# A change to a kernel

A Trainium2 kernel in raw Bass. Each change is traced through the code before it is run; then its result is given, and at the end why.

## The inputs

From the reference program:

~~~python
kernel_name = 'mk_gnn_preln_d4_gnn_r32_31c411'
~~~

The reference program's inputs, by name, type and shape:

~~~text
x: float32 [256, 512]
src: int32 [8192]
dst: int32 [8192]
edge_attr_20: float32 [8192, 20]
edge_attr_3: float32 [8192, 3]
edge_attr_64: float32 [8192, 64]
edge_type_8: int32 [8192]
edge_weight: float32 [8192]
L0_gnn_W: float32 [512, 512]
L0_gnn_b: float32 [512]
L1_gnn_W: float32 [512, 512]
L1_gnn_a_src: float32 [8, 64]
L1_gnn_a_dst: float32 [8, 64]
L1_gnn_et_emb: float32 [8, 8]
L1_gnn_ln_gamma: float32 [512]
L1_gnn_ln_beta: float32 [512]
L2_gnn_W_in2f_s: float32 [128, 128]
L2_gnn_W_in2f_v: float32 [128, 128]
L2_gnn_Wf1: float32 [20, 128]
L2_gnn_bf1: float32 [128]
L2_gnn_Wf2: float32 [128, 768]
L2_gnn_bf2: float32 [768]
L2_gnn_W1_s: float32 [256, 128]
L2_gnn_W1_v: float32 [256, 128]
L2_gnn_W2_s: float32 [128, 128]
L2_gnn_W2_v: float32 [128, 128]
L3_gnn_W1: float32 [1088, 512]
L3_gnn_b1: float32 [512]
L3_gnn_W2: float32 [512, 512]
L3_gnn_b2: float32 [512]
L3_gnn_W3: float32 [1024, 512]
L3_gnn_b3: float32 [512]
L3_gnn_W4: float32 [512, 512]
L3_gnn_b4: float32 [512]
L3_gnn_gamma: float32 [512]
L3_gnn_beta: float32 [512]
~~~

## The kernel

This version passes the check below. Parts that the changes do not touch are left out, as marked.

~~~python
from contextlib import ExitStack
import numpy as np
import concourse.bass as bass
from concourse import mybir
F32 = mybir.dt.float32
F32R = mybir.dt.float32r
BF16 = mybir.dt.bfloat16
I32 = mybir.dt.int32
U8 = mybir.dt.uint8
ALU = mybir.AluOpType
ACT = mybir.ActivationFunctionType
AX = mybir.AxisListType.X
P = 128
N = 256
NH = N // P
E = 8192
C = 512
# ... lines 18 to 22 left out
HD = 8
F = 128
# ... lines 25 to 27 left out
LOG2 = float(np.log(2.0))
Y0 = float(1.0 / np.sqrt(4.0 * np.pi))
Y1 = float(np.sqrt(3.0 / (4.0 * np.pi)))
# ... lines 31 to 40 left out
def gnn_stack(nc, d, out, layers=4):
    with ExitStack() as ctx:
        sems = {}
        def sem(name):
            if name not in sems:
                sems[name] = ctx.enter_context(nc.semaphore(name))
            return sems[name]
        def sb(name, shape, dt=F32):
            return ctx.enter_context(nc.sbuf_tensor(name, shape, dt))
# ... lines 50 to 52 left out
        PS = ctx.enter_context(nc.psum_tensor("PS", [P, 8 * BANK], F32))
        def bank(k, n=1):
            return PS[:, k * BANK:(k + n) * BANK]
# ... lines 56 to 64 left out
        X = sb("X", [P, NH, C])
        Hn = sb("Hn", [P, NH, C])
        WN = sb("WN", [P, KC, C])
        LW = sb("LW", [P, 8, C])
        V = sb("V", [P, 4, C])
# ... lines 70 to 73 left out
        nt = sb("nt", [P, 2, NH, HD])
# ... lines 75 to 82 left out
        TAB = sb("TAB", [P, 2, 2, NH, C], F32R)
        MSG_16 = under("MSG_16", 4 * 1024)
        MSG = sb("MSG", [P, 2, 2, 1024], F32R)
        HT_16 = under("HT_16", 4 * KC * GE)
        HT = sb("HT", [P, 2, 2, KC, GE], F32R)
        WF2_32 = under("WF2_32", 2 * C, F32)
        WF2 = sb("WF2", [P, 2, C], F32R)
        BF2 = sb("BF2", [64, C], F32R)
        W2S_16 = under("W2S_16", 2 * KC * C)
        W2S = sb("W2S", [P, 2, KC, C], F32R)
        B2S = sb("B2S", [64, C], F32R)
        WEA = sb("WEA", [P, 2, C], F32R)
        EA = sb("EA", [P, 2, GE], F32R)
        EB_16 = under("EB_16", 2 * GE)
# ... lines 97 to 105 stand in the diff
        EMB = sb("EMB", [HD, 3, HD], BF16)
        emb = sb("emb", [HD, HD])
        node_row16 = sb("node_row16", [P, N], BF16)
        upper = sb("upper", [P, NQ, HD])
        upper16 = sb("upper16", [P, NQ, HD], BF16)
        Yv = sb("Yv", [P, T, 3])
        fT = LW[0:RBF, 2:4]
        Wf1 = sb("Wf1", [RBF, F])
        bf1 = sb("bf1", [P, 1])
        Win = sb("Win", [P, 2, F])
        W1sv = sb("W1sv", [P, 2, 2, F])
        W2sv = sb("W2sv", [P, 2, F])
        ea_raw = L[:].rearrange("p a b -> p (a b)")
        block = ctx.enter_context(nc.Block())
        def u(off, *shape):
            n = int(np.prod(shape))
            a = U[:, off:off + n]
            if len(shape) == 2:
                a = a.rearrange("p (a b) -> p a b", a=shape[0])
            if len(shape) == 3:
                a = a.rearrange("p (a b c) -> p a b c", a=shape[0], b=shape[1])
            return a
# ... lines 128 to 132 left out
        DT16 = [MSG_16, flat(LW).bitcast(BF16)]
        ST16 = ST_16[:].rearrange("p (s h e) -> p s h e", s=2, h=NH)
# ... lines 135 to 142 left out
        l1_t = u(2056, NH, C)
# ... lines 144 to 148 left out
        d_bits2 = V[:, 3]
        w_bits = u(2048, T * HD)
        g_bits = u(2560, T * HD)
        g16 = u(3072, 256).bitcast(BF16).rearrange("p (t h) -> p t h", t=T)
        w16 = u(3328, 256).bitcast(BF16).rearrange("p (t h) -> p t h", t=T)
        batch = lambda a: a.rearrange("p (k t q h) -> p k t q h", k=2, t=QT, q=NQ)
        masks = [batch(t[:])[:, k] for t in (ST_16, DT_16) for k in range(2)]
        digits = [batch(t)[:, k] for t in (EN_16[:], flat(WN).bitcast(BF16)) for k in range(2)]
        S_a, S_b = u(0, NH, NQ * HD), u(256, NH, NQ * HD)
        l1_m = u(0, 2, C)
        l2_m = u(0, 2, 9, F)
        l2_w = u(2304, 2, 4, F)
# ... lines 161 to 167 stand in the diff
        s2 = u(3072, 2, N)
        agg3 = u(0, NH, C)
        h3T = WF2_32[:].rearrange("p (a b) -> p a b", a=KC)
        r_y, r_v, r_sq = u(3090, T), u(3090 + T, T), u(3090 + 2 * T, T, 3)
        RSQRT = ("n0", "r2", "deg", "n1", "n1o", "n2", "n3", "n3o")
        NORMS = ("n0", "n1", "n2", "n3")
        TURNS = ("n0", "n1", "n2", "n3", "n3a", "n3u")
        LAG = 5
        def l3_tile(g, m):
            n = g * G + m - LAG
            if isinstance(g, int) and not 0 <= n < T:
                return None
# ... lines 180 to 206 left out
        def _(sp):
# ... lines 208 to 210 left out
            load(sp, V[:, 0], row(d["L0_b"]), "L0_b")
# ... lines 212 to 214 left out
            if layers > 1:
                load(sp, V[:, 1], row(d["a_src"]), "l1_vectors")
            if layers > 1:
                load(sp, V[:, 2], row(d["a_dst"]), "l1_vectors")
            if layers > 1:
                load(sp, emb[:], d["emb"], "l1_vectors")
# ... lines 221 to 238 left out
            if layers > 1:
# ... lines 240 to 250 left out
                sp.wait_ge(sem("l1_esd"), 1)
                load(sp, V[:, 1], row(d["L1_gamma"]), "l1_affine")
                load(sp, V[:, 2], row(d["L1_beta"]), "l1_affine")
            if layers > 2:
                sp.wait_ge(sem("rows_cast"), 4)
                sp.wait_ge(sem("l1_mg_ps"), 1)
                load(sp, LW[:, 0], d["Wf2"][:, 0:4 * F], "l2_filter")
                load(sp, LW[0:1, 1], d["bf2"][:, 0:4 * F], "l2_filter")
                load(sp, LW[32:33, 1], d["bf2"][:, 0:4 * F], "l2_filter")
# ... lines 260 to 269 left out
            if layers > 3:
# ... lines 271 to 274 left out
                load(sp, V[:, 0], row(d["L3_b3"]), "l3_vectors")
                load(sp, V[:, 1], row(d["L3_b4"]), "l3_vectors")
                load(sp, V[:, 2], row(d["L3_gamma"]), "l3_vectors")
                load(sp, V[:, 3], row(d["L3_beta"]), "l3_vectors")
# ... lines 279 to 297 left out
                sp.wait_ge(sem("l3_tab_ps"), 2)
# ... lines 299 to 340 left out
        def _(act):
# ... lines 342 to 349 left out
            def transposed(tag, k0, dst):
                for q in range(2):
                    act.wait_ge(sem("turned_ps"), 2 * TURNS.index(tag) + q + 1)
                    act.activation(dst[:, 2 * q:2 * q + 2, :].rearrange("p a b -> p (a b)"), bank(k0 + q),
                                   ACT.Copy).then_inc(sem("turned"), 1)
# ... lines 355 to 358 left out
            for k in range(4):
                act.wait_ge(sem("in_rows"), 16 * (k + 1))
                rows = (dst_row, src_row)[k // 2]
                act.activation(rows[:, (k % 2) * (E // 2):(k % 2 + 1) * (E // 2)],
                               LW[:].rearrange("p a b -> p (a b)").bitcast(I32), ACT.Copy).then_inc(sem("rows_cast"), 1)
            rsqrt_guess("deg", rs[:, 0], rs[:, 1])
            def filt_abs(g):
                act.wait_ge(sem("l2_h_ps"), g + 1)
                if not (isinstance(g, int) and g == 0):
                    act.wait_ge(sem("l2_ssp"), g)
                act.activation(l2_s[0], bank(7), ACT.Abs, bias=bf1[:, 0:1]).then_inc(sem("l2_abs"), 1)
                act.activation(l2_s[1], bank(7), ACT.Relu, bias=bf1[:, 0:1])
            def filt_ln(g):
                act.wait_ge(sem("l2_abs"), g + 1)
                act.activation(l2_s[0], l2_s[0], ACT.Exp, scale=-1.0).then_inc(sem("l2_exp"), 1)
                act.wait_ge(sem("l2_exp"), g + 1)
                act.activation(l2_s[0], l2_s[0], ACT.Ln, bias=1.0).then_inc(sem("l2_ln"), 1)
# ... lines 376 to 381 stand in the diff
                    if free:
                        act.wait_ge(sem("l1_scat"), g * G - G)
                    act.activation(EN[:, b].rearrange("p a b -> p (a b)"),
                                   EN16[:, bass.ds(g * G, G)].rearrange("p a b -> p (a b)"),
                                   ACT.Copy).then_inc(sem("l1_en"), 1)
                def tile(t, q, free):
                    act.wait_ge(sem("l1_msg"), t + 1)
                    if free:
                        act.wait_ge(sem("l1_scat"), t - 1)
                    act.activation(MSG[:, q, 0, 0:C], l1_m[:, q], ACT.Copy).then_inc(sem("l1_hi"), 1)
                def group(i, b, first, last):
                    g = i * 2 + b
# ... lines 394 to 404 left out
                group(NG // 2 - 1, 0, False, False)
                group(NG // 2 - 1, 1, False, True)
                if layers > 2:
                    act.wait_ge(sem("in_l2_weights"), 80)
                    filt_abs(0)
                    filt_ln(0)
                norm("n1o")
            if layers > 2:
                norm("n2")
                for k in range(NH):
                    act.wait_ge(sem("turned_ps"), 2 * TURNS.index("n2") + k + 1)
                    act.activation(hT[:, :, k * P:(k + 1) * P], bank(3 + k).rearrange("p (a b) -> p a b", a=4),
# ... lines 417 to 423 stand in the diff
                    if free:
                        act.wait_ge(sem("l2_msg"), t - 1)
                    act.activation(l2_w[:, q].rearrange("p a b -> p (a b)"), bank(6), ACT.Copy,
                                   scale=ew[:, bass.ds(t, 1)]).then_inc(sem("l2_w"), 1)
                def high(t, q, free):
                    act.wait_ge(sem("l2_msg"), t + 1)
                    act.wait_ge(sem("l2_outer"), t + 1)
                    if free:
                        act.wait_ge(sem("l2_scat"), t - 1)
                    act.activation(MSG[:, q, 0], l2_m[:, q, 0:8].rearrange("p a b -> p (a b)"),
                                   ACT.Copy).then_inc(sem("l2_hi"), 1)
                def outer(t, q, free):
# ... lines 436 to 438 left out
                    for k in range(3):
                        last = act.activation(l2_m[:, q, 2 + k], l2_m[:, q, 8], ACT.Copy,
# ... lines 441 to 451 left out
                        high(t, j % 2, not (start and j < 2))
                        if j == 0 and not end:
                            filt_abs(g + 1)
                        if j == 1 and not end:
                            filt_ln(g + 1)
                act.wait_ge(sem("in_l2_weights"), 80)
                weights(0, 0, False)
                group(0, 0, True, False)
                group(0, 1, False, False)
                with act.Fori(1, NG // 2 - 1) as i:
                    group(i, 0, False, False)
# ... lines 463 to 468 stand in the diff
                chain(act.activation(s2[:, 0], s2[:, 0], ACT.Exp, scale=-1.0))
                act.activation(s2[:, 0], s2[:, 0], ACT.Ln, bias=1.0).then_inc(sem("l2_S_ln"), 1)
# ... lines 471 to 476 stand in the diff
                    if kind == "b" and isinstance(n, int) and n >= T - G:
                        act.wait_ge(sem("l3a_lo"), T)
                    elif not (isinstance(n, int) and n < ring):
                        act.wait_ge(sem(f"l3{kind}_lo"), n + 1 - ring)
                    act.activation(l3_scratch(kind, n, j), l3_bank(kind, n, j), ACT.Exp).then_inc(sem(f"l3{kind}_exp"), 1)
                def square(kind, n, j):
                    act.wait_ge(sem(f"l3{kind}_min"), n + 1)
                    act.activation(l3_scratch(kind, n, j), l3_scratch(kind, n, j), ACT.Square,
                                   bias=1.0).then_inc(sem(f"l3{kind}_sq"), 1)
                def log(kind, n, j):
                    act.wait_ge(sem(f"l3{kind}_sq"), n + 1)
# ... lines 488 to 493 left out
                fl = lambda a: a.rearrange("p a b -> p (a b)")
# ... lines 495 to 521 left out
        def _(pe):
# ... lines 523 to 557 left out
            for h in range(NH):
                for k in range(NH):
                    m = pe.matmul(bank(h), adjT[:, k, h * P:(h + 1) * P], hW[:, k, :], start=k == 0, stop=k == NH - 1)
            m.then_inc(sem("l0_ps"), 1)
            def hidden(g, b, free):
                pe.wait_ge(sem(f"in_rbf{b}"), (g - b) * 8 + 16)
                if free:
                    pe.wait_ge(sem("l2_ssp"), g)
                pe.matmul(bank(7), Wf1[:], fT[:, b], start=True, stop=True).then_inc(sem("l2_h_ps"), 1)
            if layers > 1:
                transpose_nodes("n1", Hn, 3)
                pe.wait_ge(sem("turned"), 2 * TURNS.index("n1") + 2)
# ... lines 570 to 575 stand in the diff
                for c in range(NCH):
                    pe.wait_ge(sem("l1a_onehots"), c + 1)
# ... lines 578 to 587 stand in the diff
                def sums(k):
                    for q in range(NB):
                        pe.wait_ge(sem("l1b_digits"), k * NB + q + 1)
                        for j in range(QT):
                            t = q * QT + j
                            for h in range(NH):
                                m = pe.matmul(bank(h)[:, 0:NQ * HD], EN16[:, t, h * P:(h + 1) * P],
                                              fl(digits[q][:, j]), start=t == 0, stop=t == T - 1)
                        m.then_inc(sem("l1b_sum"), 1)
                def to_edges(out, table):
                    for t in range(T):
                        for h in range(NH):
                            m = pe.matmul(out(t), DT16[h][:, t * P:(t + 1) * P], table[:, h], start=h == 0, stop=h == 1)
# ... lines 601 to 606 left out
                pe.wait_ge(sem("l1_mx"), 1)
                to_edges(lambda t: spot(3, t), MX[:].rearrange("p n a b -> p n (a b)")).then_inc(sem("l1_mg_ps"), 1)
                pe.wait_ge(sem("l1_p24"), 1)
                for t in range(T):
                    for h in range(NH):
                        m = pe.matmul(bank(2 + h)[:, 0:3 * HD], EN16[:, t, h * P:(h + 1) * P], fl(P24[:, t]),
                                      start=t == 0, stop=t == T - 1)
                m.then_inc(sem("l1_den"), 1)
                def gather(t, b, j, free):
                    if free:
                        pe.wait_ge(sem("l1_msg"), t - 1)
                    for h in range(NH):
                        m = both(bank(4 + j % 2), ST[:, b, h, j * P:(j + 1) * P], TAB[:, 0, 0, h], TAB[:, 0, 1, h],
# ... lines 620 to 654 left out
            if layers > 2:
                pe.wait_ge(sem("h_ready"), NORMS.index("n2") + 1)
                for h in range(NH):
                    for k in range(4):
                        src = Hn[:, h, 0:F] if k == 0 else Hn[:, h, F + k - 1:C:3]
# ... lines 660 to 662 left out
                for h in range(NH):
                    pe.wait_ge(sem("turned"), 2 * TURNS.index("n2") + h + 1)
                    for k in range(4):
                        m = pe.matmul(bank(5 + h)[:, k * F:(k + 1) * F], hT[:, k, h * P:(h + 1) * P],
                                      Win[:, min(k, 1)], start=True, stop=True)
                    m.then_inc(sem("l2_tab_ps"), 1)
                def gather(t, b, j, free):
                    if free:
                        pe.wait_ge(sem("l2_msg"), t - 1)
                    for h in range(NH):
                        m = both(bank(4 + j % 2), DT[:, b, h, j * P:(j + 1) * P], TAB[:, 0, 0, h], TAB[:, 0, 1, h],
                                 h == 0, h == 1)
                    m.then_inc(sem("l2_g_ps"), 1)
                def weights(t, b, j, free):
# ... lines 677 to 682 left out
                    pe.matmul(bank(6), ones[:], BF2[:], start=False, stop=True).then_inc(sem("l2_w_ps"), 1)
# ... lines 684 to 715 left out
                gather(0, 0, 0, False)
                group(0, 0, True, False)
                group(0, 1, False, False)
                with pe.Fori(1, NG // 2 - 1) as i:
                    group(i, 0, False, False)
                    group(i, 1, False, False)
                group(NG // 2 - 1, 0, False, False)
                group(NG // 2 - 1, 1, False, True)
                scatter(T - 1, NG - 1, 1, G - 1, False, True)
                for h in range(NH):
                    pe.wait_ge(sem("l2_agg"), h + 1)
                    for k in range(8):
# ... lines 728 to 738 stand in the diff
                                      start=k == 0, stop=k == 1)
                m.then_inc(sem("l2_V_ps"), 1)
                pe.wait_ge(sem("l2_SV"), 1)
                pe.wait_ge(sem("in_l2_weights"), 80)
                for h in range(NH):
                    for k in range(4):
                        m = pe.matmul(bank(h)[:, k * F:(k + 1) * F], SV[:, k, h * P:(h + 1) * P],
                                      W2sv[:, min(k, 1)], start=True, stop=True)
                m.then_inc(sem("l2_ps"), 1)
            if layers > 3:
                transpose_nodes("n3", Hn, 3)
                pe.wait_ge(sem("turned"), 2 * TURNS.index("n3") + 2)
                pe.wait_ge(sem("in_L3_W1ab"), 16)
                node_mm(5, h3T, LW).then_inc(sem("l3_tab_ps"), 1)
                node_mm(1, h3T, LW, w0=KC).then_inc(sem("l3_tab_ps"), 1)
                def edge_in(g, b, m):
# ... lines 755 to 760 left out
                    for w, oh in enumerate((ST, DT)):
                        for h in range(NH):
                            for part in range(2):
                                pe.matmul(bank(m), TAB[:, w, part, h, s], oh[:, b, h], start=w + h + part == 0,
                                          stop=False)
                    pe.matmul(bank(m), WEA[:, 0, s], EA[:, b], start=False, stop=False)
                    pe.matmul(bank(m), WEA[:, 1, s], EB[:, b], start=False, stop=True).then_inc(sem("l3a_ps"), 1)
                def edge_hid(n, b, j):
# ... lines 769 to 779 left out
                    pe.matmul(o, ones[:], B2S[:], start=False, stop=True).then_inc(sem("l3b_ps"), 1)
# ... lines 781 to 841 left out
        def _(dve):
            chain = Chain(dve, "dve_chain")
            tt, ts, stt, cp = dve.tensor_tensor, dve.tensor_scalar, dve.scalar_tensor_tensor, dve.tensor_copy
            def split(hi, lo, src):
                chain(cp(hi, src))
                return tt(lo, src, f(hi), ALU.subtract)
            def newton(y, v, t):
                chain(tt(t, y, y, ALU.mult))
                chain(tt(t, t, v, ALU.mult))
                chain(ts(t, t, -0.5, 1.5, ALU.mult, ALU.add))
                chain(tt(y, y, t, ALU.mult))
            def moments(tag, src, counted=False):
# ... lines 854 to 860 left out
                ts(rs[:, 0], mv[:, :, 1], LN_EPS, None, ALU.add).then_inc(sem("rsqrt_v"), 1)
                dve.wait_ge(sem("rsqrt_y"), RSQRT.index(tag) + 1)
                newton(rs[:, 1], rs[:, 0], rs[:, 2])
            def relu_norm(tag):
                moments(tag, X)
                for h in range(NH):
                    last = ts(Hn[:, h], X[:, h], mv[:, h, 0:1], rs[:, 1, h:h + 1], ALU.subtract, ALU.mult)
                chain(last)
                ts(Hn[:], Hn[:], 0.0, None, ALU.max).then_inc(sem("h_ready"), 1)
            def affine_norm(tag, src, gamma, beta, counted=False):
                moments(tag, src, counted)
                for h in range(NH):
                    last = stt(src[:, h], src[:, h], mv[:, h, 0:1], gamma, ALU.subtract, ALU.mult)
                chain(last)
                for h in range(NH):
                    last = stt(src[:, h], src[:, h], rs[:, 1, h:h + 1], beta, ALU.mult, ALU.add)
                chain(last)
                return tt(X[:], X[:], src, ALU.add)
            def onehot_T(dst, row_, b, g):
                for h in range(NH):
                    last = ts(dst[:, b, h], row_[:, bass.ds(g * GE, GE)], node_col[:, h:h + 1], None, ALU.is_equal)
                return last
            def onehot_E(col, b, g, tiles=range(G)):
                for j in tiles:
                    last = ts(EN[:, b, j], node_row[:], col[:, bass.ds(g * G + j, 1)], None, ALU.is_equal)
                return last
            dve.wait_ge(sem("iotas"), 3)
            chain(cp(node_row16[:], node_row[:]))
            chain(cp(upper16[:], upper[:]))
# ... lines 890 to 897 stand in the diff
            dve.wait_ge(sem("in_x"), 16)
            relu_norm("n0")
            if layers > 2:
                dve.wait_ge(sem("in_ea3"), 16)
                chain(tt(r_sq, Yv[:], Yv[:], ALU.mult))
                dve.tensor_reduce(r_v, r_sq, AX, ALU.add).then_inc(sem("rsqrt_v"), 1)
            def onehots0(i, k):
                for j in range(G):
                    t = i * G + j
                    tile = bass.ds(t + k * (T // 2), 1)
                    ts(EN16[:, tile].rearrange("p a b -> p (a b)"), node_row16[:], dst_col[:, tile], None, ALU.is_equal)
                    last = ts(SN16[k][:, bass.ds(t, 1)].rearrange("p a b -> p (a b)"), node_row16[:], src_col[:, tile],
                              None, ALU.is_equal)
                last.then_inc(sem("l0_onehots"), 1)
# ... lines 912 to 917 stand in the diff
                last = tt(hW[:, h], bank(5 + h), V[:, 0], ALU.add)
            chain(last)
            if layers > 2:
                dve.wait_ge(sem("rsqrt_y"), RSQRT.index("r2") + 1)
                newton(r_y, r_v, r_sq.rearrange("p a b -> p (a b)")[:, 0:T])
                chain(ts(r_y, r_y, Y1, None, ALU.mult))
                chain(tt(Yv[:], Yv[:], r_y.unsqueeze(2).to_broadcast([P, T, 3]), ALU.mult))
            dve.wait_ge(sem("l0_count"), 1)
            for h in range(NH):
                chain(ts(adjT[:, h], bank(h)[:, 0:N], 1.0, None, ALU.min))
            for h in range(NH):
                s = slice(h * P, (h + 1) * P)
                last = tt(adjT[:, h, s], adjT[:, h, s], ident[:], ALU.max)
            last.then_inc(sem("l0_adj"), 1)
            dve.wait_ge(sem("l0_deg"), 1)
            cp(rs[:, 0], bank(2)[:, 0:NH]).then_inc(sem("rsqrt_v"), 1)
            dve.wait_ge(sem("rsqrt_y"), RSQRT.index("deg") + 1)
            newton(rs[:, 1], rs[:, 0], rs[:, 2])
            chain(cp(dis, rs[:, 1]))
            for h in range(NH):
                last = ts(hW[:, h], hW[:, h], dis[:, h:h + 1], None, ALU.mult)
            last.then_inc(sem("l0_hW"), 1)
            dve.wait_ge(sem("l0_ps"), 1)
            for h in range(NH):
                last = stt(X[:, h], bank(h), dis[:, h:h + 1], X[:, h], ALU.mult, ALU.add)
            chain(last)
            dve.wait_ge(sem("dve_chain"), chain.n)
            done = ts(rs[:, 3], rs[:, 0], 0.0, None, ALU.mult)
            done.then_inc(sem("x_done"), 1)
            dve.wait_ge(sem("x_done"), 1)
            def filt(g, b):
                dve.wait_ge(sem("l2_ln"), g + 1)
                stt(l2_s[2], l2_s[1], -LOG2, l2_s[0], ALU.add, ALU.add).then_inc(sem("l2_ssp"), 1)
                dve.wait_ge(sem("l2_ssp"), g + 1)
                cp(HT[:, b, 0, 0], l2_s[2]).then_inc(sem("l2_hid_hi"), 1)
                dve.wait_ge(sem("l2_hid_hi"), g + 1)
                tt(HT[:, b, 1, 0], l2_s[2], f(HT[:, b, 0, 0]), ALU.subtract).then_inc(sem("l2_hid"), 1)
            if layers > 1:
                relu_norm("n1")
                dve.wait_ge(sem("rows_cast"), 4)
                for h in range(NH):
# ... lines 959 to 980 stand in the diff
                        dve.wait_ge(sem("l1a_ps"), c - 1)
                    for h in range(NH):
                        ts(ST16[:, b, h], src_row[:, bass.ds(c * CE, CE)], node_col[:, h:h + 1], None, ALU.is_equal)
                    dve.wait_ge(sem(f"in_type{b}"), i * 16 + 16)
                    ts(T8[:, b], typ[:, b], node_col[0:HD, 0:1], None, ALU.is_equal).then_inc(sem("l1a_onehots"), 1)
                onehots1(0, 0, False)
                onehots1(0, 1, False)
                with dve.Fori(1, NCH // 2) as i:
                    onehots1(i, 0, True)
                    onehots1(i, 1, True)
                def gathered(k):
# ... lines 992 to 995 left out
                chain(dve.tensor_reduce(L[:], gathered(0), AX, ALU.add))
                chain(dve.tensor_reduce(l1_em, gathered(4), AX, ALU.add))
                chain(stt(L[:], L[:], 0.2, L[:], ALU.mult, ALU.max))
                chain(stt(L[:], l1_em, 1.0, L[:], ALU.add, ALU.mult))
                chain(tt(L[:], L[:], ew[:].unsqueeze(2).to_broadcast([P, T, HD]), ALU.mult))
                chain(ts(v_bits, L[:].rearrange("p a b -> p (a b)"), 0.0, None, ALU.max))
                fl = lambda a: a.rearrange("p a b -> p (a b)")
                vi, wi, gi = (a.bitcast(I32) for a in (v_bits, w_bits, g_bits))
                di = [d_bits.bitcast(I32), d_bits2.bitcast(I32)]
                def halves(k):
# ... lines 1006 to 1009 left out
                    cp(fl(g16), gi)
                    chain(ts(wi, wi, 27, 1 << 23, ALU.logical_shift_left, ALU.bitwise_or))
                def columns():
                    for q in range(NB):
                        g = g16[:, q * QT:(q + 1) * QT].unsqueeze(2).to_broadcast([P, QT, NQ, HD])
                        last = tt(masks[q], g, upper16[:].unsqueeze(1).to_broadcast([P, QT, NQ, HD]), ALU.is_equal)
# ... lines 1016 to 1018 left out
                for k in range(NDIG):
                    w = w_bits.rearrange("p (a b) -> p a b", a=T)
                    if k:
                        dve.wait_ge(sem("l1b_match"), k)
                        if k == 1:
                            chain(tt(fl(active), di[0], bank(2), ALU.is_equal))
                        else:
                            chain(tt(g_bits, di[(k - 1) % 2], bank(2), ALU.is_equal))
                            chain(tt(fl(active), fl(active), g_bits, ALU.mult))
                        chain(tt(w16, w, active, ALU.mult))
                    else:
                        chain(cp(w16, w))
                    for q in range(NB):
                        tt(digits[q], masks[q], w16[:, q * QT:(q + 1) * QT].unsqueeze(2).to_broadcast(
                            [P, QT, NQ, HD]), ALU.mult).then_inc(sem("l1b_digits"), 1)
# ... lines 1034 to 1036 left out
                    dve.wait_ge(sem("l1b_sum"), (k + 1) * NB)
                    sums = bank(0, 2).rearrange("p (n w) -> p n w", n=NH)[:, :, 0:NQ * HD]
                    ts(S_a.bitcast(I32), sums.bitcast(I32), 27, None, ALU.logical_shift_right)
                    chain(stt(S_b, sums, 0.0, upper[:].rearrange("p a b -> p (a b)").unsqueeze(1).to_broadcast(
                        [P, NH, NQ * HD]), ALU.is_gt, ALU.mult))
                    chain(tt(S_b, S_b, S_a.bitcast(I32), ALU.add))
                    chain(dve.tensor_reduce(dig[:, k], S_b.rearrange("p n (q h) -> p n h q", q=NQ), AX, ALU.max))
                    chain(ts(dig[:, k], dig[:, k], -1.0, 0.0, ALU.add, ALU.max))
                    if k + 1 < NDIG:
                        cp(dig16[:], dig[:, k]).then_inc(sem("l1b_dig"), 1)
                        columns()
                chain(cp(digI[:], dig[:]))
# ... lines 1049 to 1055 stand in the diff
                dve.wait_ge(sem("l1_p"), 1)
                split3(lambda k: P24[:, :, k], L[:], active).then_inc(sem("l1_p24"), 1)
                def message(t, b, j, wait):
                    q = j % 2
                    dve.wait_ge(sem("l1_hs_ps"), t + 1)
                    if wait:
                        dve.wait_ge(sem("l1_lo"), t - 1)
                    p = L[:, bass.ds(t, 1)].rearrange("p a b -> p (a b)").unsqueeze(2).to_broadcast([P, HD, C // HD])
                    tt(l1_m[:, q].rearrange("p (a b) -> p a b", a=HD), bank(4 + q).rearrange("p (a b) -> p a b", a=HD),
                       p, ALU.mult).then_inc(sem("l1_msg"), 1)
                def low(t, q):
                    dve.wait_ge(sem("l1_hi"), t + 1)
                    tt(MSG[:, q, 1, 0:C], l1_m[:, q], f(MSG[:, q, 0, 0:C]), ALU.subtract).then_inc(sem("l1_lo"), 1)
# ... lines 1069 to 1084 left out
                if layers > 2:
                    dve.wait_ge(sem("in_l2_filter"), 48)
                    split(WF2[:, 0], WF2[:, 1], LW[:, 0])
                    chain(cp(BF2[0:1], LW[0:1, 1]))
                    chain(cp(BF2[32:33], LW[32:33, 1]))
                    tt(BF2[32:33], LW[32:33, 1], f(BF2[32:33]), ALU.subtract).then_inc(sem("l2_wsplit"), 1)
# ... lines 1091 to 1093 left out
                for h in range(NH):
                    chain(dve.tensor_reduce(nt[:, 0, h], bank(2 + h)[:, 0:3 * HD].rearrange("p (w h) -> p h w", w=3),
                                            AX, ALU.add))
                    chain(ts(nt[:, 0, h], nt[:, 0, h], 1e-10, None, ALU.add))
                    chain(dve.reciprocal(nt[:, 0, h], nt[:, 0, h]))
                    chain(tt(l1_t[:, h].rearrange("p (a b) -> p a b", a=HD), bank(h).rearrange("p (a b) -> p a b", a=HD),
                             nt[:, 0, h].unsqueeze(2).to_broadcast([P, HD, C // HD]), ALU.mult))
                chain(tt(l1_t, l1_t, Hn[:], ALU.add))
                dve.wait_ge(sem("in_l1_affine"), 32)
                affine_norm("n1o", l1_t, V[:, 1], V[:, 2]).then_inc(sem("x_done"), 1)
                dve.wait_ge(sem("x_done"), 2)
                ts(rs[:, 3], rs[:, 0], 0.0, None, ALU.mult).then_inc(sem("l1_out"), 1)
            if layers > 2:
# ... lines 1107 to 1113 stand in the diff
                    x = bank(4 + q).rearrange("p (a b) -> p a b", a=4)
                    y = Yv[:, bass.ds(t, 1), :].rearrange("p a b -> p (a b)")
                    dve.wait_ge(sem("l2_g_ps"), t + 1)
                    if wait:
                        dve.wait_ge(sem("l2_lo"), t - 1)
                    ts(m[:, 1], x[:, 1], y[:, 0:1], None, ALU.mult).then_inc(sem("l2_dot"), 1)
                    dve.wait_ge(sem("l2_w"), t + 1)
                    tt(m[:, 0:9:8], x[:, 0:1].to_broadcast([P, 2, F]), w[:, 0:3:2], ALU.mult).then_inc(sem("l2_sW"), 1)
                    dve.wait_ge(sem("l2_dot"), t * 3 + 1)
                    stt(m[:, 1], x[:, 2], y[:, 1:2], m[:, 1], ALU.mult, ALU.add).then_inc(sem("l2_dot"), 1)
                    tt(m[:, 5:8], x[:, 1:4], w[:, 3:4].to_broadcast([P, 3, F]), ALU.mult)
                    dve.wait_ge(sem("l2_dot"), t * 3 + 2)
                    stt(m[:, 1], x[:, 3], y[:, 2:3], m[:, 1], ALU.mult, ALU.add).then_inc(sem("l2_dot"), 1)
                    dve.wait_ge(sem("l2_dot"), t * 3 + 3)
                    tt(m[:, 1], m[:, 1], w[:, 1], ALU.mult).then_inc(sem("l2_msg"), 1)
                def low(t, q):
                    dve.wait_ge(sem("l2_hi"), t + 1)
                    tt(MSG[:, q, 1], l2_m[:, q, 0:8].rearrange("p a b -> p (a b)"), f(MSG[:, q, 0]),
                       ALU.subtract).then_inc(sem("l2_lo"), 1)
# ... lines 1133 to 1143 left out
                group(0, 1, False, False)
                with dve.Fori(1, NG // 2 - 1) as i:
                    group(i, 0, False, False)
                    group(i, 1, False, False)
                group(NG // 2 - 1, 0, False, False)
                group(NG // 2 - 1, 1, False, True)
                low(T - 1, 1)
                dve.wait_ge(sem("l2_scat"), T)
                c = 1.0 / float(np.sqrt(2 * F))
                for h in range(NH):
                    a = bank(2 * h, 2).rearrange("p (a b) -> p a b", a=8)
                    for k0, k1, scale in ((0, 1, c * Y0), (1, 2, c / float(np.sqrt(3.0))), (2, 5, c), (5, 8, c * Y0)):
# ... lines 1156 to 1162 stand in the diff
                dve.wait_ge(sem("l2_S_ln"), 1)
                stt(SV[:, 0], s2[:, 1], -LOG2, s2[:, 0], ALU.add, ALU.add).then_inc(sem("l2_SV"), 1)
                dve.wait_ge(sem("l2_ps"), 1)
                c = 1.0 / float(np.sqrt(F))
                for h in range(NH):
                    a = bank(h).rearrange("p (a b) -> p a b", a=4)
                    stt(X[:, h, 0:F], a[:, 0], c, X[:, h, 0:F], ALU.mult, ALU.add)
                    xv = X[:, h, F:C].rearrange("p (f i) -> p i f", i=3)
                    last = stt(xv, a[:, 1:4], c, xv, ALU.mult, ALU.add)
                last.then_inc(sem("x_done"), 1)
                dve.wait_ge(sem("x_done"), 3)
                ts(rs[:, 3], rs[:, 0], 0.0, None, ALU.mult).then_inc(sem("l2_out"), 1)
            if layers > 3:
                relu_norm("n3")
                dve.wait_ge(sem("in_L3_W2"), 16)
                split(W2S[:, 0], W2S[:, 1], WN[:]).then_inc(sem("l3_w2split"), 1)
                dve.wait_ge(sem("in_l3_edge_weights"), 96)
                raw = u(0, 3, C)
                chain(cp(WEA[:, 0], raw[:, 0]))
                chain(tt(WEA[0:64, 1], raw[0:64, 0], f(WEA[0:64, 0]), ALU.subtract))
                chain(cp(WEA[64:65, 1], raw[64:65, 1]))
                chain(cp(WEA[96:97, 1], raw[96:97, 1]))
                chain(tt(WEA[96:97, 1], raw[96:97, 1], f(WEA[96:97, 1]), ALU.subtract))
                chain(cp(B2S[0:1], raw[0:1, 2]))
                chain(cp(B2S[32:33], raw[32:33, 2]))
                chain(tt(B2S[32:33], raw[32:33, 2], f(B2S[32:33]), ALU.subtract))
                def features(g, b):
                    dve.wait_ge(sem("in_ea"), g * 32 + 32)
                    cp(EA[:, b], ea_raw).then_inc(sem("l3_ea_hi"), 1)
                    dve.wait_ge(sem("l3_ea_hi"), g + 1)
                    tt(EA[64:P, b], ea_raw[64:P], f(EA[64:P, b]), ALU.subtract)
                    cp(EB[0:64, b], ea_raw[0:64]).then_inc(sem("l3_ea"), 1)
                def onehots(g, b, wait):
                    if wait:
                        dve.wait_ge(sem("l3a_ps"), g * G - G)
                    features(g, b)
                    onehot_T(ST, src_row, b, g)
                def onehots_D(g, b):
                    onehot_T(DT, dst_row, b, g).then_inc(sem("l3_onehots"), 1)
                def onehots_E(g, b, wait):
                    if wait:
                        dve.wait_ge(sem("l3_scat"), g * G - G)
                    onehot_E(dst_col, b, g).then_inc(sem("l3_en"), 1)
# ... lines 1206 to 1214 stand in the diff
                    dve.wait_ge(sem(f"l3{kind}_exp"), n + 1)
                    ts(buf, buf, CLAMP, None, ALU.min).then_inc(sem(f"l3{kind}_min"), 1)
                def mish(kind, n, j):
                    buf, x = l3_scratch(kind, n, j), l3_bank(kind, n, j)
                    dve.wait_ge(sem(f"l3{kind}_q"), n + 1)
                    stt(buf, buf, 1.0, x, ALU.subtract, ALU.mult, reverse0=True).then_inc(sem(f"l3{kind}_y"), 1)
                def parts(kind, n, j, p):
                    early = isinstance(n, int)
                    if kind == "a":
                        buf, used = l3_scratch(kind, n, j), "l3b_ps"
                        hi, lo = HT[:, p, 0, j], HT[:, p, 1, j]
                        count = None if early and n < 2 * G else n - j - G
# ... lines 1227 to 1234 left out
                    cp(hi, buf).then_inc(sem(f"l3{kind}_hi"), 1)
                    dve.wait_ge(sem(f"l3{kind}_hi"), n + 1)
                    tt(lo, buf, f(hi), ALU.subtract).then_inc(sem(f"l3{kind}_lo"), 1)
                fl = lambda a: a.rearrange("p a b -> p (a b)")
# ... lines 1239 to 1276 left out
                for h in range(NH):
                    last = cp(agg3[:, h], bank(6 + h))
                last.then_inc(sem("l3_agg"), 1)
                dve.wait_ge(sem("in_l3_vectors"), 64)
                for h in range(NH):
                    tt(Hn[:, h], Hn[:, h], V[:, 1], ALU.add)
                def bias(h):
                    dve.wait_ge(sem("l3_u_ps"), h + 1)
                    tt(UA[0][:, h], bank(4 + h), V[:, 0], ALU.add).then_inc(sem("l3_u_in"), 1)
# ... lines 1286 to 1288 left out
                def mish_u(h):
                    dve.wait_ge(sem("l3_u_q"), h + 1)
                    stt(UA[0][:, h], UA[1][:, h], 1.0, UA[0][:, h], ALU.subtract, ALU.mult,
                        reverse0=True).then_inc(sem("l3_u"), 1)
                def turned_u(h):
                    dve.wait_ge(sem("turned_ps"), 2 * TURNS.index("n3u") + h + 1)
                    cp(hT[:, :, h * P:(h + 1) * P], bank(h).rearrange("p (a b) -> p a b", a=KC)).then_inc(sem("turned"), 1)
# ... lines 1296 to 1303 left out
                for h in range(NH):
                    dve.wait_ge(sem("l3_out_ps"), h + 1)
                    chain(tt(UA[1][:, h], bank(2 + h), Hn[:, h], ALU.add))
                    last = dve.bn_stats(stats[:, h], UA[1][:, h])
                chain(last)
                affine_norm("n3o", UA[1], V[:, 2], V[:, 3], counted=True).then_inc(sem("x_done"), 1)
_INS = {
    "x": lambda a: a["x"].reshape(NH, P, C).transpose(1, 0, 2),
    "idx_cols": lambda a: np.stack([a["src"].reshape(T, P).T, a["dst"].reshape(T, P).T], 1),
    "idx_rows": lambda a: np.stack([a["src"], a["dst"]]),
    "type_rows": lambda a: np.broadcast_to(a["edge_type_8"], (HD, E)),
# ... lines 1315 to 1323 left out
    "emb": lambda a: a["L1_gnn_et_emb"],
    "L1_gamma": lambda a: a["L1_gnn_ln_gamma"],
    "L1_beta": lambda a: a["L1_gnn_ln_beta"],
    "Win": lambda a: np.stack([a["L2_gnn_W_in2f_s"], a["L2_gnn_W_in2f_v"]], 1),
    "Wf1": lambda a: a["L2_gnn_Wf1"],
    "bf1": lambda a: a["L2_gnn_bf1"].reshape(F, 1),
    "Wf2": lambda a: a["L2_gnn_Wf2"].reshape(F, 3, F, 2).transpose(0, 1, 3, 2).reshape(F, 6 * F),
    "bf2": lambda a: a["L2_gnn_bf2"].reshape(3, F, 2).transpose(0, 2, 1).reshape(1, 6 * F),
    "W1sv": lambda a: np.stack([a["L2_gnn_W1_s"], a["L2_gnn_W1_v"]]).reshape(2, F, 2, F).transpose(1, 0, 2, 3),
    "W2sv": lambda a: np.stack([a["L2_gnn_W2_s"], a["L2_gnn_W2_v"]], 1),
# ... lines 1334 to 1345 left out
def kernel(**inputs):
# ... lines 1347 to 1349 left out
    given = {k: np.asarray(v) for k, v in inputs.items()}
    arrays, aps = {}, {}
    for name, layout in _INS.items():
        a = np.ascontiguousarray(layout(given))
# ... lines 1354 to 1358 left out
    return np.ascontiguousarray(r.results[0]["out_x"].transpose(1, 0, 2).reshape(N, C))
~~~

## The check

Each version is built for the chip and then run in the instruction-level simulator with its race detector on. The run must end, and the outputs must be finite and agree with the reference within bounds. A version can fail by a data race, a semaphore race, a deadlock, NaN or inf, wrong values, a read of memory that it has not written, or a refusal by the build. The simulator fills memory that was never written with NaN and refuses most reads of bytes that still belong to an earlier tile.

## Change 1, to the kernel above

~~~diff
--- before.py
+++ after.py
@@ -97,9 +97,9 @@
         EB = sb("EB", [P, 2, GE], F32R)
         ones = sb("ones", [64, P], F32R)
         L = sb("L", [P, T, HD])
-        NT = sb("NT", [P, 2, NH, 3, HD], BF16)
+        NT = sb("NT", [P, 2 * NH, 3, HD], BF16)
         MX = sb("MX", [P, NH, 3, HD], BF16)
-        part = sb("part", [P, NH * HD])
+        part = sb("part", [P, 2 * NH * HD])
         dig = sb("dig", [P, NDIG, NH, HD])
         digI = sb("digI", [P, NDIG, NH, HD], I32)
         dig16 = sb("dig16", [P, NH, HD], BF16)
@@ -161,7 +161,6 @@
         l2_s = [WN[:, k, :] for k in range(4)]
         UA = [u(0, 2, C), u(1024, 2, C)]
         l3_buf = {"a": [u(m * GE, GE) for m in range(G)], "b": [u(2048 + k * C, C) for k in range(2)]}
-        l2_tab = [u(0, NH, C)[:, h] for h in range(NH)]
         l2_agg = u(0, NH, 8, F)
         aggT = WN[:].rearrange("p a b -> p (a b)").rearrange("p (a b) -> p a b", a=8)
         SV = u(2048, 4, N)
@@ -376,6 +375,9 @@
             if layers > 1:
                 norm("n1")
                 transposed("n1", 3, hT)
+                act.wait_ge(sem("l1_h_ps"), 1)
+                for h in range(NH):
+                    act.activation(TAB[:, 0, 0, h], bank(5 + h), ACT.Copy).then_inc(sem("l1_tab_hi"), 1)
                 act.wait_ge(sem("l1_shift"), 1)
                 act.activation(L[:], L[:], ACT.Exp).then_inc(sem("l1_p"), 1)
                 def onehots_E(g, b, free):
@@ -417,7 +419,7 @@
                                    ACT.Copy).then_inc(sem("turned"), 1)
                 for k in range(NH):
                     act.wait_ge(sem("l2_tab_ps"), k + 1)
-                    act.activation(l2_tab[k], bank(5 + k), ACT.Copy,
+                    act.activation(TAB[:, 0, 0, k], bank(5 + k), ACT.Copy,
                                    scale=float(1.0 / np.sqrt(F))).then_inc(sem("l2_tab"), 1)
                 def weights(t, q, free):
                     act.wait_ge(sem("l2_w_ps"), t + 1)
@@ -463,6 +465,10 @@
                     group(i, 1, False, False)
                 group(NG // 2 - 1, 0, False, False)
                 group(NG // 2 - 1, 1, False, True)
+                act.wait_ge(sem("l2_aggT_ps"), 1)
+                for k in (0, 3):
+                    act.activation(aggT[:, 2 * k:2 * k + 2].rearrange("p a b -> p (a b)"), bank(4 + k),
+                                   ACT.Copy).then_inc(sem("l2_aggT_act"), 1)
                 act.wait_ge(sem("l2_S_ps"), 1)
                 chain(act.activation(s2[:, 0], bank(4)[:, 0:N], ACT.Abs))
                 act.activation(s2[:, 1], bank(4)[:, 0:N], ACT.Relu)
@@ -471,6 +477,10 @@
             if layers > 3:
                 norm("n3")
                 transposed("n3", 3, h3T)
+                for w in range(2):
+                    act.wait_ge(sem("l3_tab_ps"), w + 1)
+                    for h in range(NH):
+                        act.activation(TAB[:, w, 0, h], bank((5, 1)[w] + h), ACT.Copy).then_inc(sem("l3_tab_hi"), 1)
                 def start(kind, n, j):
                     act.wait_ge(sem(f"l3{kind}_ps"), n + 1)
                     ring = G if kind == "a" else 2
@@ -570,6 +580,7 @@
                 pe.wait_ge(sem("in_L1_W"), 16)
                 node_mm(5, hT, WN).then_inc(sem("l1_h_ps"), 1)
                 pe.wait_ge(sem("l1_esd"), 1)
+                pe.wait_ge(sem("l1_tab"), 1)
                 def spot(k, t):
                     return PS[:, k * BANK + t * PART:k * BANK + t * PART + 3 * HD]
                 fl = lambda a: a.rearrange("p a b -> p (a b)")
@@ -578,10 +589,10 @@
                     for j in range(CE // P):
                         t = c * (CE // P) + j
                         for h in range(NH):
-                            pe.matmul(spot(0, t), ST16[:, c % 2, h, j * P:(j + 1) * P], fl(NT[:, 0, h]),
+                            pe.matmul(spot(0, t), ST16[:, c % 2, h, j * P:(j + 1) * P], fl(NT[:, h]),
                                       start=h == 0, stop=False)
                         for h in range(NH):
-                            pe.matmul(spot(0, t), DT16[h][:, t * P:(t + 1) * P], fl(NT[:, 1, h]),
+                            pe.matmul(spot(0, t), DT16[h][:, t * P:(t + 1) * P], fl(NT[:, NH + h]),
                                       start=False, stop=h == 1)
                         m = pe.matmul(spot(4, t), T8[:, c % 2, j * P:(j + 1) * P], fl(EMB[:]), start=True, stop=True)
                     m.then_inc(sem("l1a_ps"), 1)
@@ -728,11 +739,13 @@
                         m = pe.transpose(bank(4 + k // 2)[:, (k % 2) * N + h * P:(k % 2) * N + h * P + P],
                                          l2_agg[:, h, k], ident[:])
                 m.then_inc(sem("l2_aggT_ps"), 1)
-                pe.wait_ge(sem("l2_aggT"), 1)
+                pe.wait_ge(sem("l2_aggT_act"), 1)
                 pe.wait_ge(sem("in_l2_weights"), 80)
                 for k in range(2):
                     m = pe.matmul(bank(4)[:, 0:N], W1sv[:, 0, k], aggT[:, k], start=k == 0, stop=k == 1)
                 m.then_inc(sem("l2_S_ps"), 1)
+                pe.wait_ge(sem("l2_aggT_act"), 2)
+                pe.wait_ge(sem("l2_aggT"), 1)
                 for c in range(3):
                     for k in range(2):
                         m = pe.matmul(bank(5 + c)[:, 0:N], W1sv[:, 1, k], aggT[:, 2 + 3 * k + c],
@@ -890,8 +903,6 @@
             chain(ts(upper[:], upper[:], float(NQ), 1.0, ALU.mult, ALU.add))
             chain(ts(ident[:], node_row[:, 0:P], node_col[:, 0:1], None, ALU.is_equal))
             chain(dve.memset(one_col[:], 1.0))
-            for a, v in ((ones, 1.0), (BF2, 0.0), (B2S, 0.0), (WEA, 0.0), (EB, 1.0)):
-                chain(dve.memset(f(a[:]), v))
             dve.wait_ge(sem("in_idx"), 16)
             chain(cp(src_col[:], idx_raw[:, 0]))
             chain(cp(dst_col[:], idx_raw[:, 1]))
@@ -912,6 +923,8 @@
             for k in range(2):
                 with dve.Fori(0, NG // 2) as i:
                     onehots0(i, k)
+            for a, v in ((ones, 1.0), (BF2, 0.0), (B2S, 0.0), (WEA, 0.0), (EB, 1.0)):
+                chain(dve.memset(f(a[:]), v))
             dve.wait_ge(sem("l0_hW_ps"), 1)
             dve.wait_ge(sem("in_L0_b"), 16)
             for h in range(NH):
@@ -959,22 +972,30 @@
                     for c in range(E // 2048):
                         e = slice(c * 2048, (c + 1) * 2048)
                         ts(DT16[h][:, e], dst_row[:, e], node_col[:, h:h + 1], None, ALU.is_equal)
+                dve.wait_ge(sem("in_l1_vectors"), 48)
+                chain(cp(EMB[:, 0], emb[:]))
+                chain(tt(part[0:HD, 0:HD], emb[:], EMB[:, 0], ALU.subtract))
+                chain(cp(EMB[:, 1], part[0:HD, 0:HD]))
+                chain(tt(part[0:HD, 0:HD], part[0:HD, 0:HD], EMB[:, 1], ALU.subtract))
+                chain(cp(EMB[:, 2], part[0:HD, 0:HD]))
                 dve.wait_ge(sem("l1_h_ps"), 1)
-                dve.wait_ge(sem("in_l1_vectors"), 48)
-                for h in range(NH):
-                    split(TAB[:, 0, 0, h], TAB[:, 0, 1, h], bank(5 + h))
+                for h in range(NH):
+                    dve.wait_ge(sem("l1_tab_hi"), h + 1)
                     for w in range(2):
-                        chain(tt(l1_t[:, h], bank(5 + h), V[:, 1 + w], ALU.mult))
-                        chain(dve.tensor_reduce(nt[:, w, h], l1_t[:, h].rearrange("p (a b) -> p a b", a=HD), AX, ALU.add))
+                        last = tt(l1_t[:, w], bank(5 + h), V[:, 1 + w], ALU.mult)
+                    chain(last)
+                    chain(dve.tensor_reduce(nt[:, :, h], l1_t.rearrange("p n (a b) -> p n a b", a=HD), AX, ALU.add))
                 def split3(dst, src, rest):
                     chain(cp(dst(0), src))
                     chain(tt(rest, src, dst(0), ALU.subtract))
                     chain(cp(dst(1), rest))
                     chain(tt(rest, rest, dst(1), ALU.subtract))
                     return cp(dst(2), rest)
-                for w in range(2):
-                    chain(split3(lambda k: NT[:, w, :, k], nt[:, w], part[:].rearrange("p (a b) -> p a b", a=NH)))
-                split3(lambda k: EMB[:, k], emb[:], part[0:HD, 0:HD]).then_inc(sem("l1_esd"), 1)
+                split3(lambda k: NT[:, :, k], nt[:].rearrange("p a b c -> p (a b) c"),
+                       part[:].rearrange("p (a b) -> p a b", b=HD)).then_inc(sem("l1_esd"), 1)
+                for h in range(NH):
+                    last = tt(TAB[:, 0, 1, h], bank(5 + h), f(TAB[:, 0, 0, h]), ALU.subtract)
+                last.then_inc(sem("l1_tab"), 1)
                 def onehots1(i, b, wait):
                     c = i * 2 + b
                     if wait:
@@ -1049,7 +1070,7 @@
                 for k in range(1, NDIG):
                     chain(stt(digI[:, 0], digI[:, 0], DIGIT, digI[:, k], ALU.logical_shift_left, ALU.bitwise_or))
                 split3(lambda k: MX[:, :, k], f(digI[:, 0]),
-                       part[:].rearrange("p (a b) -> p a b", a=NH)).then_inc(sem("l1_mx"), 1)
+                       part[:, 0:NH * HD].rearrange("p (a b) -> p a b", a=NH)).then_inc(sem("l1_mx"), 1)
                 dve.wait_ge(sem("l1_mg_ps"), 1)
                 chain(dve.tensor_reduce(active, gathered(3), AX, ALU.add))
                 tt(L[:], L[:], active, ALU.subtract).then_inc(sem("l1_shift"), 1)
@@ -1107,7 +1128,8 @@
                 relu_norm("n2")
                 for h in range(NH):
                     dve.wait_ge(sem("l2_tab"), h + 1)
-                    last = split(TAB[:, 0, 0, h], TAB[:, 0, 1, h], l2_tab[h])
+                    last = stt(TAB[:, 0, 1, h], bank(5 + h), float(1.0 / np.sqrt(F)), f(TAB[:, 0, 0, h]),
+                               ALU.mult, ALU.subtract)
                 last.then_inc(sem("l2_ready"), 1)
                 def message(t, q, wait):
                     m, w = l2_m[:, q], l2_w[:, q]
@@ -1156,7 +1178,7 @@
                         last = ts(l2_agg[:, h, k0:k1], a[:, k0:k1], scale, None, ALU.mult)
                     last.then_inc(sem("l2_agg"), 1)
                 dve.wait_ge(sem("l2_aggT_ps"), 1)
-                cp(aggT.rearrange("p a b -> p (a b)"), bank(4, 4)).then_inc(sem("l2_aggT"), 1)
+                cp(aggT[:, 2:6].rearrange("p a b -> p (a b)"), bank(5, 2)).then_inc(sem("l2_aggT"), 1)
                 dve.wait_ge(sem("l2_V_ps"), 1)
                 for k in range(3):
                     cp(SV[:, 1 + k], bank(5 + k)[:, 0:N])
@@ -1206,9 +1228,9 @@
                 onehots(0, 0, False)
                 onehots_D(0, 0)
                 for w in range(2):
-                    dve.wait_ge(sem("l3_tab_ps"), w + 1)
                     for h in range(NH):
-                        last = split(TAB[:, w, 0, h], TAB[:, w, 1, h], bank((5, 1)[w] + h))
+                        dve.wait_ge(sem("l3_tab_hi"), w * NH + h + 1)
+                        last = tt(TAB[:, w, 1, h], bank((5, 1)[w] + h), f(TAB[:, w, 0, h]), ALU.subtract)
                 last.then_inc(sem("l3_ready"), 1)
                 def clamp(kind, n, j):
                     buf = l3_scratch(kind, n, j)
~~~

### Trace

1. Hunks in order.
 - `NT` becomes `[P, 2*NH, 3, HD]` with the same bytes; `part` grows from 16 to 32 floats.
 - The view `l2_tab` in `U` goes.
 - ACT, layer 1: copies banks 5 and 6 to `TAB[:, 0, 0, h]`, counts `l1_tab_hi`.
 - ACT, layer 2: the scaled copy goes to `TAB[:, 0, 0, k]`.
 - ACT: copies banks 4 and 7 to `aggT`, counts `l2_aggT_act`.
 - ACT, layer 3: copies banks 5, 6, 1, 2 to `TAB[:, w, 0, h]`, counts `l3_tab_hi`.
 - PE: adds `l1_tab`, new `NT` indices, `l2_aggT_act` at 1 and at 2, and a later `l2_aggT`.
 - DVE: five memsets move behind the layer 0 one-hots.
 - DVE, layer 1: `EMB` first, a two-plane reduce, one `split3` for `NT`, then the low tables.
 - DVE: `MX` slice, layer 2 `stt`, half-size `aggT` copy, layer 3 low tables.

2. `NT` and `part`. `nt[:].rearrange("p a b c -> p (a b) c")` is [P, 4, 8]; `part` with b=8 is [P, 4, 8]; `NT[:, :, k]` is [P, 4, 8]. Row w*2+h holds vector w, half h. PE reads `NT[:, h]` for sources and `NT[:, NH + h]` for destinations, so w=0 and w=1 land as before. The `MX` call takes `part[:, 0:16]` as [P, 2, 8]. Growth is 64 bytes. Shapes agree.

3. Layer 1 reduction. For h=0, two `tt` write `l1_t[:, 0]` and `l1_t[:, 1]`; `chain(last)` sits on the second. Can the reduce see the first incomplete? The Trainium skill, on PSUM, states that VectorE's queue is strict FIFO, and the counted instruction is the later of two equal-sized ones. The reduce turns [P, 2, 8, 64] into [P, 2, 8], matching `nt[:, :, 0]`. It is chained, so h=1 may overwrite `l1_t`. `V[:, 1]` and `V[:, 2]` come under `in_l1_vectors` 48, now awaited earlier.

4. `sp` reloads `V[:, 1]` after `l1_esd`. That increment now sits on the last `cp` of the `NT` split, which follows all chained reductions and therefore every read of `V`. `EMB`, which PE reads too, is finished by a `chain` before it. No gap for the reload.

5. Layer 1 banks. ACT and DVE both work on banks 5 and 6. At h=0 DVE waits `l1_tab_hi` ≥ 1, when ACT has left bank 5 and may be in bank 6; at h=1 it waits ≥ 2, when ACT has left bank 6. The low loop reads banks 5 and 6 after both counts. Two engines never share a bank.

6. Does PE overwrite bank 5 or 6 before the low loop has read them? `l1_esd` is now raised before that loop, and `spot(4, t)` starts at bank 4 and advances by `PART`. The added `pe.wait_ge(sem("l1_tab"), 1)` stands before the first `spot` matmul, and `l1_tab` is raised by the h=1 subtraction, the last read of bank 6. This wait also gives PE the high tables, since DVE had `l1_tab_hi` 2 first.

7. Could the early ACT write to `TAB` hit a reader? It comes after `l1_h_ps`, the same PE event that formerly gated DVE's write. The DVE one-hots for `DT16` may run meanwhile, but they read `dst_row`, which layer 3 still needs as data, so it cannot share `TAB` bytes. `MSG_16` and `LW`, their outputs, are other tensors.

8. ACT progress in layer 1: it now blocks on `l1_h_ps`, which PE gives after `turned` and `in_L1_W`; the two `turned` increments come from `transposed("n1", 3, hT)` just above. DVE's `l1_tab_hi` wait follows. No cycle.

9. Memsets. `ones`, `BF2`, `B2S`, `WEA`, `EB` are read in layers 2 and 3. `BF2` rows are written after `in_l2_filter`, and `WEA`, `B2S` rows in layer 3, all later on DVE and after chained memsets. `EB` has a name beneath it, `EB_16`. Could a layer 0 operand live there? An `SN16[k]` holds 32 tiles of 256 bf16, 16 KiB, while `EB` is 2*GE words per partition. With GE = G*P and the l3 buffers (`u(m * GE, GE)` for G of them, then 2048), GE is 512, so `EB` is 4 KiB and too small. `T8` is written in layer 1, after the memsets. The tenant of `EB_16` itself is in left-out lines; nothing printed puts a live layer 0 value there.

10. Layer 2 table. ACT writes hi = bank(5+k)*s with `l2_tab`; DVE computes `bank(5 + h)` * s minus hi, one PSUM and one SBUF input, which the Trainium skill permits on PSUM. DVE now reads banks 5 and 6 itself. At h=0 ACT may be in bank 6, not 5. PE's later users are `gather` (banks 4, 5) and `weights` (bank 6). The gather needs low `TAB`, completed by `l2_ready`, and `gather(0, 0, 0, False)` is printed before the groups. The lines with the `l2_ready` wait and the first `weights` are left out; no printed line puts a bank 6 write ahead of it.

11. ACT writes `TAB[:, 0, 0, 0]` after `l2_tab_ps` 1 while PE may still do h=1 from `hT`. Before, DVE wrote the same bytes after `l2_tab`, itself gated by the same `l2_tab_ps` 1, so the write has the same PE event before it. Layer 1 gathers of `TAB` precede on PE's ordered queue. Closed.

12. `aggT`. Transposes fill bank 4+k//2. ACT moves bank 4 to slots 0:2 and bank 7 to 6:8; DVE moves banks 5, 6 to 2:6, 1024 elements each side. PE waits `l2_aggT_act` 1 before matmuls into bank 4 reading slots 0 and 1; ACT is then in bank 7, DVE in 5 or 6. Matmuls into 5, 6, 7 follow count 2 and `l2_aggT` 1, and their slots 2+3k+c run 2..7. Both increments are ACT's, in order, so the wait at 1 has one meaning. The overwritten `l2_s[0]` was last read by DVE under `l2_ssp`, before `l2_agg` and hence before `l2_aggT_ps`.

13. Layer 3. Counts w*2+h+1 run 1, 2, 3, 4 for banks 5, 6, 1, 2, matching ACT's order. PE may write banks 1, 2 while ACT reads 5, 6; ACT waits `l3_tab_ps` 2 for the former. DVE follows one bank behind. The dropped `l3_tab_ps` wait on DVE is carried through ACT. `edge_in` reads low `TAB`, finished only at `l3_ready`. ACT's `start` comes after its copies, and DVE's earlier `features` need only loads, so neither blocks the other.

14. Values: hi is F32R written by ACT as `MSG` already is, and lo subtracts that stored hi, so any difference in rounding is taken up. Every suspicion on printed lines closed. The riskiest new access is DVE's late read of banks 5 and 6 in layer 1, covered by `pe.wait_ge(sem("l1_tab"), 1)`; the remaining doubt is the unprinted first bank 6 write in layer 2. The forecast is a pass.

Verdict before the run: it passes the check (chance of passing: 86 in 100).

### Result

The version passed the check.

## Why change 1 passed

A near version failed with a data race:

~~~text
PsumBankConflict: PSUM bank conflict (core 0): Activation READ(PS) and the earlier DVE READ(PS) both use PSUM bank 5, partitions 0-31, and nothing orders them: the earlier instruction is DVE instruction #203 and engine Activation is only synchronized with DVE instructions through #189.
Prior Instruction I-4381 : DVE TensorTensor wait:S[l1_h_ps]>=1 out=[dt.float32@U_set+2056:[[3584, 128], [1, 512]]] in=[dt.float32@PS_set+2560:[[4096, 128], [1, 512]], dt.float32@V_set+512:[[2048, 128], [1, 512]]] op=AluOpType.mult 
[cut]
~~~

From that version to this one:

~~~diff
--- before.py
+++ after.py
@@ -481,6 +481,5 @@
                     act.wait_ge(sem("l3_tab_ps"), w + 1)
                     for h in range(NH):
-                        last = act.activation(TAB[:, w, 0, h], bank((5, 1)[w] + h), ACT.Copy)
-                    last.then_inc(sem("l3_tab_hi"), 1)
+                        act.activation(TAB[:, w, 0, h], bank((5, 1)[w] + h), ACT.Copy).then_inc(sem("l3_tab_hi"), 1)
                 def start(kind, n, j):
                     act.wait_ge(sem(f"l3{kind}_ps"), n + 1)
@@ -981,9 +980,10 @@
                 chain(cp(EMB[:, 2], part[0:HD, 0:HD]))
                 dve.wait_ge(sem("l1_h_ps"), 1)
-                for w in range(2):
-                    for h in range(NH):
-                        last = tt(l1_t[:, h], bank(5 + h), V[:, 1 + w], ALU.mult)
+                for h in range(NH):
+                    dve.wait_ge(sem("l1_tab_hi"), h + 1)
+                    for w in range(2):
+                        last = tt(l1_t[:, w], bank(5 + h), V[:, 1 + w], ALU.mult)
                     chain(last)
-                    chain(dve.tensor_reduce(nt[:, w], l1_t.rearrange("p n (a b) -> p n a b", a=HD), AX, ALU.add))
+                    chain(dve.tensor_reduce(nt[:, :, h], l1_t.rearrange("p n (a b) -> p n a b", a=HD), AX, ALU.add))
                 def split3(dst, src, rest):
                     chain(cp(dst(0), src))
@@ -994,5 +994,4 @@
                 split3(lambda k: NT[:, :, k], nt[:].rearrange("p a b c -> p (a b) c"),
                        part[:].rearrange("p (a b) -> p a b", b=HD)).then_inc(sem("l1_esd"), 1)
-                dve.wait_ge(sem("l1_tab_hi"), NH)
                 for h in range(NH):
                     last = tt(TAB[:, 0, 1, h], bank(5 + h), f(TAB[:, 0, 0, h]), ALU.subtract)
@@ -1230,6 +1229,6 @@
                 onehots_D(0, 0)
                 for w in range(2):
-                    dve.wait_ge(sem("l3_tab_hi"), w + 1)
                     for h in range(NH):
+                        dve.wait_ge(sem("l3_tab_hi"), w * NH + h + 1)
                         last = tt(TAB[:, w, 1, h], bank((5, 1)[w] + h), f(TAB[:, w, 0, h]), ALU.subtract)
                 last.then_inc(sem("l3_ready"), 1)
~~~

The place that the near version shows to be at risk is layer 1, where ACT's high-table copies and DVE's `tt(l1_t[:, w], bank(5 + h), ...)` both read banks 5 and 6 after the same `l1_h_ps`. The passing version puts `dve.wait_ge(sem("l1_tab_hi"), h + 1)` before each half. DVE enters bank 5 after ACT's bank 5 copy completes, and enters bank 6 after the count reaches 2. The low subtractions follow both counts.

The near version waited only on `l1_h_ps` before these multiplies. Its `dve.wait_ge(sem("l1_tab_hi"), NH)` came later, before the low loop. The message names the pair's first member, a DVE TensorTensor with `wait:S[l1_h_ps]>=1` reading `PS_set+2560` and `V_set+512`. It conflicts with an Activation read of bank 5, partitions 0-31. ACT is synchronized with DVE only through #189, while the multiply is #203. The ACT instruction is cut off in the message; it is likely the `TAB[:, 0, 0, h]` copy.

The deciding rule comes from the message, and the Trainium skill on PSUM agrees: two engines may not use one bank and quadrant at once, and reads against reads raise `PSUM_COLLISION`. Sharing `l1_h_ps` orders each reader after PE, not against the other. The chip was not run.

The trace in hindsight. The forecast was right. Step 5 decided it: it gave the counts 1 and 2 that keep ACT and DVE out of the same bank, the fault that the near version shows. Step 14 instead ranked the later PE overwrite, held by `l1_tab`, as the riskiest access; that is a different hazard from the one the near run displayed.



Step 9 left the tenant of `EB_16` open, and step 10 left open the `l2_ready` wait and the first bank 6 write. Step 13's `edge_in` order also rested on left-out lines. The pass leaves no simulator fault at these places, though it does not show the unprinted lines.

To carry over. When a copy out of PSUM moves to another engine while the first engine still reads the same banks, check that each bank's second reader waits for the other's completed read, since a shared wait on the producer does not order two readers.
